# A change to a kernel

A Trainium2 kernel in raw Bass for eight cores. Each change is traced through the code before it is run; then its result is given, and at the end why.

## The inputs

From the reference program:

~~~python
kernel_name = 'mk_seq_postln_d1_jaxref_1024_4c9ab9'
def setup_inputs(seed: int = 0):
    np.random.seed(seed)
    _w = jnp.asarray
    def _L0_attn_setup():
        import jax, jax.numpy as jnp
        import numpy as np
        import math
        B, T, C = (2, 2048, 1024)
        H, L = (16, 64)
        DH = C // H
        DHE = DH // 2
        THETA = 10000.0
        def _rope_cache(t, dim):
            inv_freq = 1.0 / THETA ** (jnp.arange(0, dim, 2, dtype=jnp.float32) / dim)
            freqs = jnp.arange(t, dtype=jnp.float32)[:, None] * inv_freq[None, :]
            emb = jnp.concatenate((freqs, freqs), axis=-1)
            return (jnp.cos(emb), jnp.sin(emb))
        def _apply_rope(x, cos, sin):
            x1 = x[..., 0::2]
            x2 = x[..., 1::2]
            rot = jnp.stack((-x2, x1), axis=-1).reshape(x.shape)
            return x * cos[None, None] + rot * sin[None, None]
        key = jax.random.key(seed)
        ks = jax.random.split(key, 10)
        s = 0.02
        return {'x': jax.random.normal(ks[0], (B, T, C), jnp.float32), 'Wq_down': jax.random.normal(ks[1], (C, H * L), jnp.float32) * s, 'Wk_down': jax.random.normal(ks[2], (C, H * L), jnp.float32) * s, 'Wv_down': jax.random.normal(ks[3], (C, H * L), jnp.float32) * s, 'Wq_up_c': jax.random.normal(ks[4], (L, DHE), jnp.float32) * s, 'Wq_up_e': jax.random.normal(ks[5], (L, DHE), jnp.float32) * s, 'Wk_up_c': jax.random.normal(ks[6], (L, DHE), jnp.float32) * s, 'Wk_up_e': jax.random.normal(ks[7], (L, DHE), jnp.float32) * s, 'Wv_up': jax.random.normal(ks[8], (L, DH), jnp.float32) * s, 'Wc': jax.random.normal(ks[9], (C, C), jnp.float32) * s}
    _L0_attn_in = _L0_attn_setup()
    def _L0_ffn_setup():
        import jax, jax.numpy as jnp
        import numpy as np
        EMB_DIM = 1024
        HIDDEN = int(2 / 3 * 4 * EMB_DIM)
        NUM_EXPERTS = 8
        TOP_K = 2
        B, S = (4, 1024)
        key = jax.random.key(seed)
        ks = jax.random.split(key, 5)
        sc = 1.0 / np.sqrt(EMB_DIM)
        sh = 1.0 / np.sqrt(HIDDEN)
        return {'x': jax.random.normal(ks[0], (B, S, EMB_DIM), dtype=jnp.float32), 'Wg': jax.random.normal(ks[1], (NUM_EXPERTS, EMB_DIM), dtype=jnp.float32) * sc, 'W1': jax.random.normal(ks[2], (NUM_EXPERTS, HIDDEN, EMB_DIM), dtype=jnp.float32) * sc, 'W2': jax.random.normal(ks[3], (NUM_EXPERTS, HIDDEN, EMB_DIM), dtype=jnp.float32) * sc, 'W3': jax.random.normal(ks[4], (NUM_EXPERTS, EMB_DIM, HIDDEN), dtype=jnp.float32) * sh}
    _L0_ffn_in = _L0_ffn_setup()
    _d = {
        "L0_attn_x": _L0_attn_in["x"],
        "L0_attn_Wq_down": _L0_attn_in["Wq_down"],
        "L0_attn_Wk_down": _L0_attn_in["Wk_down"],
        "L0_attn_Wv_down": _L0_attn_in["Wv_down"],
        "L0_attn_Wq_up_c": _L0_attn_in["Wq_up_c"],
        "L0_attn_Wq_up_e": _L0_attn_in["Wq_up_e"],
        "L0_attn_Wk_up_c": _L0_attn_in["Wk_up_c"],
        "L0_attn_Wk_up_e": _L0_attn_in["Wk_up_e"],
        "L0_attn_Wv_up": _L0_attn_in["Wv_up"],
        "L0_attn_Wc": _L0_attn_in["Wc"],
        "L0_ffn_Wg": _L0_ffn_in["Wg"],
        "L0_ffn_W1": _L0_ffn_in["W1"],
        "L0_ffn_W2": _L0_ffn_in["W2"],
        "L0_ffn_W3": _L0_ffn_in["W3"],
    }
    _x0 = _d["L0_attn_x"]
    _d["L0_attn_x"] = jax.random.normal(jax.random.fold_in(jax.random.key(seed), 1), (8, 2048, 1024), dtype=_x0.dtype)
    del _x0
    return _d
~~~

## The kernel

This version passes the check below. Parts that the changes do not touch are left out, as marked.

~~~python
import numpy as np
import concourse.bass as bass
import concourse.mybir as mybir
from concourse.bass_utils import run_bass_kernel_spmd
from contextlib import ExitStack
F32 = mybir.dt.float32
I32 = mybir.dt.int32
BF16 = mybir.dt.bfloat16
AX = mybir.AxisListType.X
ALU = mybir.AluOpType
AF = mybir.ActivationFunctionType
T = 2048
C = 1024
NCT = 8
NH = 16
NPAIR = 8
NTB = 16
NE = 8
NHT = 22
HIDP = 2816
EPS = 1e-5
SCALE = 0.125
CAP = 576
HALF = CAP // 2
CTILES = (128, 128, 128, 128, 64)
NCTL = len(CTILES)
ROWS = 2048
BIG = 4096
RING = 16
OVB = 4
ROOT = float(0x5f3759df)
NU = 32
NW = 64
FOLDS = [(0, 0), (1, 0), (2, 0), (2, 1), (2, 2), (2, 3), (0, 1), (1, 1),
# ... lines 35 to 38 left out
PAIR_SWAP = [i ^ 1 for i in range(32)]
def steps_of(u):
    return 4 * (u // 8 + 1)
# ... lines 42 to 44 left out
NSTEP = STEP0[-1]
def where(g):
    u = 0
    while STEP0[u + 1] <= g:
        u += 1
    return u, g - STEP0[u]
def low(u, kc):
    return max(0, kc - 4 * (u // 8)) * 128
def first_jobs():
    out = [("F", f, h) for f in (0, 1) for h in range(2)] + [("Q", 0, 0), ("K", 0, 0)]
    out += [("F", f, h) for f in range(2, 6) for h in range(2)]
    out += [("V", 0, i) for i in range(4)]
    out += [("F", f, h) for f in (6, 7) for h in range(2)] + [("Q", 1, 0), ("K", 1, 0)]
    return out
def second_jobs():
    return [("F", f, h) for f in range(8, NF0) for h in range(2)]
def output_jobs(w):
    out = []
    if 0 <= w < NW // 2:
        out.append(("W", w, 0))
    if w >= 4 and w % 2 == 0 and (w - 4) // 2 < NTB:
        out.append(("G", (w - 4) // 2, 0))
    if w in (12, 20):
        out.append(("P", (w - 12) // 8, 0))
    if 0 <= w - 2 < NW // 2:
        out.append(("X", w - 2, 0))
    return out
def unit_jobs(u):
    tc, p = u // 8, u % 8
    out = []
    if tc == 0 and p + 2 < NPAIR:
        out += [("F", f, h) for f in (NF0 + 2 * p, NF0 + 2 * p + 1) for h in range(2)]
    if u + 2 < NU:
        out += [("Q", u + 2, 0), ("K", u + 2, 0)]
    if p < 4:
        out.append(("V", 2 * tc + 1, p))
    elif tc < 3:
        out.append(("V", 2 * tc + 2, p - 4))
    return out + output_jobs(u - 8)
BATCHES = [(0, 4), (4, 4), (8, 4), (12, 3), (15, 1)]
NQ = len(BATCHES)
LAST_OF = {t0 + n - 1: q for q, (t0, n) in enumerate(BATCHES)}
LAST_JOBS = [("G", 10, 0), ("W", 24, 0), ("W", 25, 0), ("W", 26, 0), ("X", 22, 0),
             ("X", 23, 0), ("W", 27, 0), ("G", 11, 0), ("W", 28, 0), ("W", 29, 0),
             ("X", 24, 0), ("X", 25, 0), ("W", 30, 0), ("G", 12, 0), ("W", 31, 0),
             ("X", 26, 0), ("X", 27, 0), ("G", 13, 0), ("P", 2, 0), ("X", 28, 0),
             ("X", 29, 0), ("G", 14, 0), ("X", 30, 0), ("X", 31, 0), ("P", 3, 0),
             ("G", 15, 0), ("P", 4, 0), ("N", 0, 0)]
JOBS = {}
BANK = {}
BEFORE = {}
EMPTIED = {}
ORDER = first_jobs() + second_jobs()
for _u in range(NU):
    ORDER += unit_jobs(_u)
_n = {"D": 0, "A": 0}
_in = {}
for _i, _k in enumerate(ORDER + LAST_JOBS):
    _e = "A" if _k[0] in "FVX" else "D"
    _n[_e] += 1
    JOBS[_k] = _i
    EMPTIED[_k] = (_e, _n[_e])
    BANK[_k] = 6 + _i % 2 if _i < len(ORDER) else (_i - len(ORDER)) % 8
    BEFORE[_k] = _in[BANK[_k]] if BANK[_k] in _in else None
    _in[BANK[_k]] = _k
def halves(key):
    return 2 if key[0] in "QKVW" else 1
def chunk_table(u):
    parts = [(k, h) for k in unit_jobs(u) for h in range(halves(k))]
    n = steps_of(u)
    m = len(parts)
    return [parts[s * m // n:(s + 1) * m // n] for s in range(n)]
def _host_consts():
    theta = 10000.0
    inv = 1.0 / theta ** (np.arange(0, 32, 2, dtype=np.float64) / 32.0)
    tt = np.arange(T, dtype=np.float64)[:, None] * inv[None, :]
    emb = np.concatenate([tt, tt], axis=1)
    sign = np.where(np.arange(32) % 2 == 0, -1.0, 1.0)[:, None]
    cs = np.zeros((2, 128, T), dtype=np.float32)
    for base in (0, 64):
        cs[0, base:base + 32, :] = 1.0
        cs[0, base + 32:base + 64, :] = np.cos(emb).T
        cs[1, base + 32:base + 64, :] = np.sin(emb).T * sign
    return np.ascontiguousarray(cs.reshape(2, 128, 4, 512).transpose(2, 1, 0, 3))
def _route_consts():
    rc = np.zeros((128, 16 + 32 + 128), dtype=np.float32)
    rc[:, 0:16] = np.arange(16)[None, :] * 128 + np.arange(128)[:, None]
    rc[:, 16:48] = np.tile(8.0 - np.arange(8), 4)[None, :]
    rc[:, 48:176] = np.triu(np.ones((128, 128)), 1)
    return rc
def build():
    nc = bass.Bass("TRN2", target_bir_lowering=False)
    x_d = nc.dram_tensor("x", [T, C], F32, kind="ExternalInput").ap()
    xT_d = nc.dram_tensor("xT", [C, T], F32, kind="ExternalInput").ap()
    wt_d = [nc.dram_tensor(n, [C, C], F32, kind="ExternalInput").ap()
            for n in ("wqT", "wkT", "wvT")]
    wc_d = nc.dram_tensor("wc", [C, C], F32, kind="ExternalInput").ap()
    bd_d = nc.dram_tensor("bd", [128, 3, 128], F32, kind="ExternalInput").ap()
    wgT_d = nc.dram_tensor("wgT", [C, NE], F32, kind="ExternalInput").ap()
    w12_d = nc.dram_tensor("w12", [NE, NHT, 128, NCT * 256], F32,
                           kind="ExternalInput").ap()
    w12l_d = nc.dram_tensor("w12l", [NE, 128, NCT * 128], F32, kind="ExternalInput").ap()
    w3_d = nc.dram_tensor("w3", [NE, NHT, 128, C], F32, kind="ExternalInput").ap()
    cs_d = nc.dram_tensor("cs", [4, 128, 2, 512], F32, kind="ExternalInput").ap()
    rc_d = nc.dram_tensor("rc", [128, 176], F32, kind="ExternalInput").ap()
    out_d = nc.dram_tensor("out", [T, C], F32, kind="ExternalOutput").ap()
    acc_d = nc.dram_tensor("acc", [T, C], F32, kind="Internal").ap()
    keep_d = nc.dram_tensor("keep", [T, C], F32, kind="Internal").ap()
    xb_d = nc.dram_tensor("xb", [T, C], BF16, kind="Internal").ap()
    meta_d = nc.dram_tensor("meta", [NE * ROWS, 4], I32, kind="Internal").ap()
    es = ExitStack()
    def sem(name):
        return es.enter_context(nc.semaphore(name))
    def at(name, shape, dt, offset):
        return nc.alloc_sbuf_tensor_at(name, shape, dt, offset=offset)
    pS = es.enter_context(nc.psum_tensor("pS", [128, 2048], F32))
    px = [es.enter_context(nc.psum_tensor(f"px{i}", [128, 512], F32))
          for i in range(4)]
    def bank(b, rows=slice(0, 128), lo=0, hi=512):
        if b < 4:
            return pS[rows, b * 512 + lo:b * 512 + hi]
        return px[b - 4][rows, lo:hi]
    def spare(key):
        return BANK[key]
    place = [16512]
    def small(name, shape, dt, width):
        o = place[0]
        place[0] = o + -(-width // 32) * 32
        return at(name, shape, dt, o)
    ident_bf = small("ident_bf", [128, 128], BF16, 256)
    ones_bf = small("ones_bf", [128, 128], BF16, 256)
    cshift = small("cshift", [128, 2], F32, 8)
    nmean = small("nmean", [128, 2], F32, 8)
    rc = small("rc_s", [128, 48], F32, 192)
    stats = small("stats", [128, 2, 2, 6], F32, 96)
    mv = small("mv", [128, 2, 2], F32, 16)
    rstd = small("rstd", [128, 2], F32, 8)
    nmr = small("nmr", [128, 2], F32, 8)
    var = small("var", [128, 2], F32, 8)
    hvar = small("hvar", [128, 2], F32, 8)
    seed = small("seed", [128, 2], I32, 8)
    nt = small("nt", [128, 2], F32, 8)
    ohb = small("ohb", [128, 4, 8], BF16, 64)
    runf = small("runf", [128, 8], F32, 32)
# ... lines 189 to 213 left out
    KT = at("KT", [128, NPAIR, T], BF16, oK)
    V = at("V", [128, NTB, C], BF16, oK + 32768)
# ... lines 216 to 218 left out
    x1b = at("x1b", [128, 2, C], BF16, oR + 40960)
    P = at("P", [128, 4, 2, 512], BF16, oR + 45056)
    QT = at("QT", [128, 3, 512], BF16, oR + 53248)
# ... lines 222 to 226 left out
    def early(name, shape, dt, width):
        o = gap[0]
        gap[0] = o + -(-width // 32) * 32
        return at(name, shape, dt, o)
# ... lines 231 to 276 left out
    s_fill = sem("s_fill")
    s_xr = [sem(f"s_xr{i}") for i in range(2)]
    s_res = sem("s_res")
    s_ln = sem("s_ln")
    s_rs = sem("s_rs")
    s_x1 = sem("s_x1")
    s_xs = [sem(f"s_xs{i}") for i in range(2)]
    s_ch = sem("s_ch")
    s_ge = sem("s_ge")
    s_pl = sem("s_pl")
    s_ms = sem("s_ms")
    s_fl = sem("s_fl")
    s_z = sem("s_z")
# ... lines 290 to 306 left out
    def bc8(ap, n):
        return ap.rearrange("p (j o) -> p j o", o=1).to_broadcast([128, n, 8])
    def rows_of(tb):
        return xlast[:, tb - 14, :] if tb >= 14 else xres[:, tb % 2, :]
    def scores_psum(g):
        o = 1024 * (g % 2)
        return pS[:, o:o + 1024].rearrange("p (h n) -> p h n", h=2)
    def third_psum(k, h):
        rows = CTILES[k % NCTL]
        if rows == 64:
            return bank(4 + 2 * (k % 2), slice(64 * h, 64 * h + 64))
        return bank(4 + 2 * (k % 2) + h)
    def done(key):
        return JOBS[key] + 1
    def emptied_by_dve(key):
        assert EMPTIED[key][0] == "D"
        return EMPTIED[key][1]
    def emptied_by_act(key):
        assert EMPTIED[key][0] == "A"
        return EMPTIED[key][1]
    masked = []
    for g in range(NSTEP):
        u, kc = where(g)
        masked.append((masked[-1] if masked else 0) + (kc >= 4 * (u // 8)))
    IOA = bass.IndirectOffsetOnAxis
    last_token = nc.gpsimd.to_reg(T - 1)
    last_row = nc.gpsimd.to_reg(NE * ROWS - 1)
    with nc.Block() as block:
        @block.gpsimd
        def _(g):
            g.dma_start(out=bd[:], in_=bd_d).then_inc(s_bd, 16)
            def x_load(tc):
                if tc >= 2:
                    g.wait_ge(s_job, max(done(("K", 8 * (tc - 2) + 7, 0)),
                                         done(("V", 2 * (tc - 2) + 1, 3))))
                g.dma_start(out=xT[:, tc % 2, :, :],
                            in_=xT_d[:, tc * 512:(tc + 1) * 512].rearrange(
                                "(c p) t -> p c t", p=128)).then_inc(s_xT[tc % 2], 16)
            def raw_load(f):
                m, p = FOLDS[f]
                if f >= 8:
                    g.wait_ge(s_job, done(("F", f - 8, 1)))
                g.dma_start(out=raw[:, f % 8, :], in_=wt_d[m][p * 128:(p + 1) * 128, :]
                            ).then_inc(s_raw[f % 8], 16)
# ... lines 351 to 353 left out
            g.memset(cshift[:, 0:1], -20.0)
            g.memset(cshift[:, 1:2], EPS).then_inc(s_const, 1)
            for f in range(2, 8):
                raw_load(f)
# ... lines 358 to 379 left out
            def w12_load(j):
                if j >= RING:
                    g.wait_ge(s_h2, j - RING + 1)
                e, ht = j // NHT, j % NHT
                tile = w12s[:, j % RING].rearrange("p ct m h -> p (ct m h)")
                if ht == NHT - 1:
                    g.dma_start(out=tile[:, 0:NCT * 128], in_=w12l_d[e]
                                ).then_inc(s_w12[j % RING], 16)
                else:
                    g.dma_start(out=tile, in_=w12_d[e, ht]).then_inc(s_w12[j % RING], 16)
            def w3_load(e, ht):
                if e > 0 and ht == 0:
                    g.wait_ge(s_w3, NCTL * e)
                g.dma_start(out=w3s[:, ht, :], in_=w3_d[e, ht]
                            ).then_inc(s_w3l[ht // 11], 16)
            def scatter_meta(q):
                t0, n = BATCHES[q]
                if q == 0:
                    g.wait_ge(s_fill, 16)
                g.wait_ge(s_pl, 7 * (q + 1))
                for tb in range(t0, t0 + n):
                    for c in range(2):
                        g.indirect_dma_start(
                            out=meta_d, out_offset=IOA(ap=slot[:, tb, c:c + 1], axis=0),
                            in_=mrow[:, tb, c, :], in_offset=None,
                            bounds_check=last_row, oob_is_err=False
                        ).then_inc(s_ms, 16)
            for u in range(NU):
# ... lines 408 to 411 left out
                if u == 3:
                    g.dma_start(out=wcb[:], in_=wc_d.rearrange("(ct p) f -> p ct f", p=128)
                                ).then_inc(s_wc, 16)
                if p == 7 and tc < 2:
                    x_load(tc + 2)
                if u == 22:
                    scatter_meta(0)
                if u == 30:
                    scatter_meta(1)
                if tc == 3 and p < 7:
                    if p == 0:
                        g.wait_ge(s_job, done(("K", 24, 0)))
                        w12_load(0)
                    g.wait_ge(s_job, done(("K", 25 + p, 0)))
                    w12_load(p + 1)
                    if p == 5:
                        g.wait_ge(s_job, done(("V", 7, 3)))
                        for j in range(8, 12):
                            w12_load(j)
                if u == NU - 1:
                    g.wait_ge(s_job, done(("K", NU - 1, 0)))
                    for j in range(12, RING):
                        w12_load(j)
                for kc in range(4 * tc, steps_of(u)):
                    st = STEP0[u] + kc
                    lo = low(u, kc)
                    blk = P[:, st % 4, :, lo:lo + 128]
# ... lines 439 to 448 left out
            def x_gather(e):
                g.wait_ge(s_mt[e], 16 * 2)
                if e == 0:
                    g.wait_ge(s_z, NCTL)
                else:
                    g.wait_ge(s_tp, 2 * NCTL * e)
                for i, rows in enumerate(CTILES):
                    g.indirect_dma_start(
                        out=xrow[i][0:rows, :], out_offset=None, in_=xb_d,
                        in_offset=IOA(ap=mt[0:rows, e, i, 0:1], axis=0),
                        bounds_check=last_token, oob_is_err=False).then_inc(s_xg[i], 16)
            def acc_gather(e):
                if e > 0:
                    for i in range(3):
                        g.wait_ge(s_as[i], 16 * len(range(i, NCTL * e, 3)))
                for i, rows in enumerate(CTILES):
                    g.indirect_dma_start(
                        out=accg[0:rows, i, :], out_offset=None, in_=acc_d,
                        in_offset=IOA(ap=mt[0:rows, e, i, 0:1], axis=0),
                        bounds_check=last_token, oob_is_err=False).then_inc(s_ag, 16)
            for i in range(2):
                g.wait_ge(s_xs[i], 16 * 3 * NTB // 2)
            x_gather(0)
            g.wait_ge(s_job, done(("X", NW // 2 - 1, 0)))
            g.memset(accg[:], 0.0).then_inc(s_z, 1)
            for ht in range(NHT):
                w3_load(0, ht)
            g.wait_ge(s_z, NCTL + 2)
            acc_gather(0)
            def acc_scatter(e, i):
                k, rows = e * NCTL + i, CTILES[i]
                g.wait_ge(s_r, k + 1)
                g.indirect_dma_start(
                    out=acc_d, out_offset=IOA(ap=mt[0:rows, e, i, 1:2], axis=0),
                    in_=rb[0:rows, k % 3, :], in_offset=None,
                    bounds_check=last_token, oob_is_err=False).then_inc(s_as[k % 3], 16)
            def out_scatter(e, i):
                k, rows = e * NCTL + i, CTILES[i]
                g.wait_ge(s_y, k + 1)
                g.indirect_dma_start(
                    out=out_d, out_offset=IOA(ap=mt[0:rows, e, i, 2:3], axis=0),
                    in_=yb[0:rows, k % 2, :], in_offset=None,
                    bounds_check=last_token, oob_is_err=False).then_inc(s_os[k % 2], 16)
# ... lines 492 to 512 left out
        def _(s):
            def cs_load(tc):
                if tc >= 2:
                    s.wait_ge(s_rp, 4 * 8 * (tc - 1))
                s.dma_start(out=cs[:, tc % 2, :, :], in_=cs_d[tc]
                            ).then_inc(s_cs[tc % 2], 16)
# ... lines 519 to 521 left out
            cs_load(2)
            def x_rows(tb):
                s.dma_start(out=rows_of(tb), in_=x_d[tb * 128:(tb + 1) * 128, :]
                            ).then_inc(s_xr[tb % 2], 16)
            s.wait_ge(s_job, done(("F", len(FOLDS) - 1, 1)))
            x_rows(0)
            x_rows(1)
            for tb in range(NTB):
                rows = slice(tb * 128, (tb + 1) * 128)
                s.wait_ge(s_x1, 2 * tb + 1)
                s.dma_start(out=xb_d[rows, :], in_=x1b[:, tb % 2, :]
                            ).then_inc(s_xs[tb % 2], 16)
                s.wait_ge(s_x1, 2 * tb + 2)
                for dst in (acc_d, keep_d):
                    s.dma_start(out=dst[rows, :], in_=rows_of(tb)
                                ).then_inc(s_xs[tb % 2], 16)
                if tb == 1:
                    cs_load(3)
                if tb + 2 < 14:
                    s.wait_ge(s_xs[tb % 2], 16 * 3 * (tb // 2 + 1))
                    x_rows(tb + 2)
                if tb == 10:
                    s.wait_ge(s_rp, 4 * NU)
                if tb == 10 or tb == 11:
                    s.wait_ge(s_xr[tb % 2], 16 * 7)
                    x_rows(tb + 4)
            s.wait_ge(s_ms, 16 * 2 * NTB)
            for e in range(NE):
                s.dma_start(out=mt[:, e, 0:4, :],
                            in_=meta_d[e * ROWS:e * ROWS + 512, :].rearrange(
                                "(i p) c -> p i c", p=128)).then_inc(s_mt[e], 16)
                s.dma_start(out=mt[0:64, e, 4, :],
                            in_=meta_d[e * ROWS + 512:e * ROWS + CAP, :]
                            ).then_inc(s_mt[e], 16)
        @block.tensor
        def _(t):
            def spare_free(key):
                if BEFORE[key] is not None:
                    who, count = EMPTIED[BEFORE[key]]
                    t.wait_ge(s_jD if who == "D" else s_jA, count)
            def fold(key):
                _, f, h = key
                m, p = FOLDS[f]
                if h == 0:
                    t.wait_ge(s_raw[f % 8], 16 * (f // 8 + 1))
                spare_free(key)
                for ci in range(4):
                    ct = 4 * h + ci
                    mm = t.matmul(bank(spare(key), lo=ci * 128, hi=ci * 128 + 128),
                                  lhsT=raw[:, f % 8, ct * 128:(ct + 1) * 128],
                                  rhs=bd[:, m, :], start=True, stop=True)
                mm.then_inc(s_job, 1)
            def project(key, half):
# ... lines 575 to 577 left out
                if half == 0:
                    spare_free(key)
                    t.wait_ge(s_jA, emptied_by_act(("F", FOLDS.index((m, p)), 1)))
                    t.wait_ge(s_xT[tc % 2], 16 * (tc // 2 + 1))
                for ct in range(4 * half, 4 * half + 4):
# ... lines 583 to 615 left out
                if half == 1:
                    mm.then_inc(s_job, 1)
            def transposed(key):
                _, x, _ = key
                tb, h = x // 2, x % 2
                spare_free(key)
                t.wait_ge(s_x1, 2 * tb + 1)
                for ci in range(4):
                    ct = 4 * h + ci
                    mm = t.matmul(bank(spare(key), lo=ci * 128, hi=ci * 128 + 128),
                                  lhsT=x1b[:, tb % 2, ct * 128:(ct + 1) * 128],
                                  rhs=ident_bf[:], start=True, stop=True)
                mm.then_inc(s_job, 1)
            def gates(key):
                tb = key[1]
                spare_free(key)
                t.wait_ge(s_jA, emptied_by_act(("X", 2 * tb + 1, 0)))
                for ct in range(NCT):
                    mm = t.matmul(bank(spare(key), hi=8), lhsT=x1T[:, ct, :],
                                  rhs=wgb[:, ct, :], start=(ct == 0),
                                  stop=(ct == NCT - 1))
                mm.then_inc(s_job, 1)
# ... lines 638 to 651 left out
            def count(key):
                spare_free(key)
                t.wait_ge(s_pl, 7 * NQ)
                t.matmul(bank(spare(key), hi=8), lhsT=ones_bf[:], rhs=runb[:], start=True,
                         stop=True).then_inc(s_job, 1)
# ... lines 657 to 734 left out
            t.wait_ge(s_E, NSTEP)
            t.wait_ge(s_yc, NU)
            t.wait_ge(s_lz, NU)
            for key in LAST_JOBS:
                for half in range(halves(key)):
# ... lines 740 to 759 left out
            def last_tile(e):
                j = e * NHT + NHT - 1
                t.wait_ge(s_w12[j % RING], 16 * (j // RING + 1))
                t.wait_ge(s_s1, j)
                tile = w12s[:, j % RING].rearrange("p ct m h -> p (ct m h)")
                for ct in range(NCT):
                    for h in range(2):
                        mm = t.matmul(bank(h, hi=HALF),
                                      lhsT=tile[:, ct * 128:(ct + 1) * 128],
                                      rhs=xg[:, e % 2, ct, h * HALF:(h + 1) * HALF],
                                      start=(ct == 0), stop=(ct == NCT - 1))
                mm.then_inc(s_h2, 1)
# ... lines 772 to 819 left out
        def _(v):
            def scale_and_bias(done, o, p, b):
                c = slice(b, b + 1)
                v.wait_ge(done, o)
                v.tensor_scalar_add(var[p, c], mv[p, b, 1:2], EPS).then_inc(done, 1)
                v.wait_ge(done, o + 1)
                v.tensor_scalar(seed[p, c], var[p, c].bitcast(I32), 1, None,
                                op0=ALU.logical_shift_right).then_inc(done, 1)
                v.tensor_scalar_mul(hvar[p, c], var[p, c], -0.5).then_inc(done, 1)
                v.wait_ge(done, o + 3)
                v.tensor_scalar(rstd[p, c].bitcast(I32), seed[p, c], -1.0, ROOT,
# ... lines 831 to 844 left out
            def rotate(key):
                kind, u, _ = key
                tc, p = u // 8, u % 8
                r = 2 * u + "QK".index(kind)
                b = bank(spare(key))
                v.wait_ge(s_job, done(key))
                v.wait_ge(s_cs[tc % 2], 16 * (tc // 2 + 1))
                if r > 0:
                    v.wait_ge(s_rp, 2 * r)
                v.tensor_mul(rt1[:], b, cs[:, tc % 2, 0, :])
                v.stream_shuffle(rt2[:], b, PAIR_SWAP).then_inc(s_jD, 1)
                v.wait_ge(s_jD, emptied_by_dve(key))
                v.tensor_mul(rt2[:], rt2[:], cs[:, tc % 2, 1, :]).then_inc(s_rp, 1)
                v.wait_ge(s_rp, 2 * r + 1)
                if kind == "K":
                    dst = KT[:, p, tc * 512:(tc + 1) * 512]
                else:
                    dst = QT[:, u % 3, :]
                    if u >= 3:
                        v.wait_ge(s_S, STEP0[u - 2])
                v.tensor_add(dst, rt1[:], rt2[:]).then_inc(s_rp, 1)
            def take_y(u):
                v.wait_ge(s_AV, STEP0[u + 1])
                if u == 0:
                    v.wait_ge(s_fill, 16)
                else:
                    v.wait_ge(s_nrm, u)
                v.tensor_copy(ysb[:], bank(4)).then_inc(s_yc, 1)
            def scale_y(u):
                tc, p = u // 8, u % 8
                v.wait_ge(s_yc, u + 1)
                v.wait_ge(s_rz, u + 1)
                if p == 0 and tc == 1:
                    v.wait_ge(s_job, done(("F", len(FOLDS) - 1, 1)))
                if p == 0 and tc >= 2:
                    v.wait_ge(s_job, done(("W", 8 * (tc - 2) + 7, 0)))
                v.tensor_mul(yT[:, tc % 2, p, :], ysb[:], rsum[:]).then_inc(s_nrm, 1)
            def residual(key):
                _, w, _ = key
                tb, fh = w // 2, w % 2
                b = tb % 2
                x = rows_of(tb)
                c = slice(fh * 512, fh * 512 + 512)
                v.wait_ge(s_job, done(key))
                if fh == 0:
                    v.wait_ge(s_xr[b], 16 * (tb // 2 + 1))
                v.tensor_add(x[:, c], bank(spare(key)), x[:, c]).then_inc(s_jD, 1)
                if fh == 1:
                    o = 3 * tb
                    v.wait_ge(s_jD, emptied_by_dve(key))
                    if tb >= 2:
                        v.wait_ge(s_x1, 2 * tb - 2)
                    v.bn_stats(stats[:, b, 0, :], x[:, 0:512])
                    v.bn_stats(stats[:, b, 1, :], x[:, 512:1024]).then_inc(s_ln, 1)
                    v.wait_ge(s_ln, o + 1)
                    v.bn_aggr(mv[:, b, :], stats[:, b, :, :]).then_inc(s_ln, 1)
                    v.wait_ge(s_ln, o + 2)
                    v.tensor_scalar_mul(nmean[:, b:b + 1], mv[:, b, 0:1], -1.0
                                        ).then_inc(s_ln, 1)
            def choose(q):
                t0, n = BATCHES[q]
                o = 15 * q
                rr = rc[:, 16:16 + 8 * n].rearrange("p (j e) -> p j e", e=8)
                v.wait_ge(s_jD, emptied_by_dve(("G", t0 + n - 1, 0)))
                v.reduce_max(m1[:, 0:n], lg[:, 0:n, :], axis=AX).then_inc(s_ch, 1)
                v.wait_ge(s_ch, o + 1)
                v.tensor_tensor(eq[:, 0:n, :], lg[:, 0:n, :], bc8(m1[:, 0:n], n), op=ALU.is_ge).then_inc(s_ch, 1)
                v.wait_ge(s_ch, o + 2)
                v.tensor_mul(wt[:, 0:n, :], eq[:, 0:n, :], rr).then_inc(s_ch, 1)
                v.wait_ge(s_ch, o + 3)
                v.reduce_max(k1[:, 0:n], wt[:, 0:n, :], axis=AX).then_inc(s_ch, 1)
                v.wait_ge(s_ch, o + 4)
                v.tensor_tensor(oh1[:, 0:n, :], wt[:, 0:n, :], bc8(k1[:, 0:n], n), op=ALU.is_equal
                                ).then_inc(s_ch, 1)
                v.wait_ge(s_ch, o + 5)
                v.scalar_tensor_tensor(lg2[:, 0:n, :], in0=oh1[:, 0:n, :], scalar=-1e30, in1=lg[:, 0:n, :],
                                       op0=ALU.mult, op1=ALU.add).then_inc(s_ch, 1)
                v.wait_ge(s_ch, o + 6)
                v.reduce_max(m2[:, 0:n], lg2[:, 0:n, :], axis=AX).then_inc(s_ch, 1)
                v.wait_ge(s_ch, o + 7)
                v.tensor_tensor(eq[:, 0:n, :], lg2[:, 0:n, :], bc8(m2[:, 0:n], n), op=ALU.is_ge).then_inc(s_ch, 1)
                v.wait_ge(s_ch, o + 8)
                v.tensor_mul(wt[:, 0:n, :], eq[:, 0:n, :], rr).then_inc(s_ch, 1)
                v.wait_ge(s_ch, o + 9)
                v.reduce_max(k2[:, 0:n], wt[:, 0:n, :], axis=AX).then_inc(s_ch, 1)
                v.wait_ge(s_ch, o + 10)
                v.tensor_tensor(oh2[:, 0:n, :], wt[:, 0:n, :], bc8(k2[:, 0:n], n), op=ALU.is_equal
                                ).then_inc(s_ch, 1)
                v.wait_ge(s_ch, o + 11)
                v.tensor_sub(gd[:, 0:n], m2[:, 0:n], m1[:, 0:n]).then_inc(s_ch, 1)
                v.tensor_add(ohb[:, 0:n, :], oh1[:, 0:n, :], oh2[:, 0:n, :]).then_inc(s_ch, 1)
                v.tensor_tensor(lo1[:, 0:n], k1[:, 0:n], k2[:, 0:n], op=ALU.is_gt).then_inc(s_ch, 1)
                v.wait_ge(s_ch, o + 14)
                v.scalar_tensor_tensor(ra[:, 0:n], in0=lo1[:, 0:n], scalar=float(BIG),
                                       in1=rc[:, t0:t0 + n], op0=ALU.mult,
                                       op1=ALU.add).then_inc(s_ch, 1)
# ... lines 941 to 978 left out
            def logits(key):
                tb = key[1]
                q = [i for i, (t0, n) in enumerate(BATCHES) if t0 <= tb < t0 + n][0]
                v.wait_ge(s_job, done(key))
                if tb == BATCHES[q][0] and q > 0:
                    v.wait_ge(s_ch, 15 * q)
                v.tensor_copy(lg[:, tb - BATCHES[q][0], :], bank(spare(key), hi=8)
                              ).then_inc(s_jD, 1)
# ... lines 987 to 990 left out
            for key in first_jobs():
                if key[0] in "QK":
                    rotate(key)
            for u in range(NU):
                if u > 0:
                    take_y(u - 1)
                if u in (19, 27):
                    choose((u - 19) // 8)
                for key in unit_jobs(u):
                    if key[0] in "QK":
                        rotate(key)
                    if key[0] == "Q":
                        if u > 0:
                            scale_y(u - 1)
                    elif key[0] == "W":
                        if u + 2 >= NU:
                            scale_y(u - 1)
                        residual(key)
                    elif key[0] == "G":
                        logits(key)
                    elif key[0] == "P":
                        place_tokens(key[1])
            take_y(NU - 1)
            scale_y(NU - 1)
            for key in LAST_JOBS:
                if key[0] == "W":
                    residual(key)
                elif key[0] == "G":
                    logits(key)
                    if key[1] in LAST_OF:
                        choose(LAST_OF[key[1]])
                elif key[0] == "P":
                    place_tokens(key[1])
# ... lines 1024 to 1031 left out
            def gated(e, ht):
                j = e * NHT + ht
                v.wait_ge(s_s1, j + 1)
                v.wait_ge(s_h2, j + 1)
                if ht == 0 and e > 0:
                    v.wait_ge(s_w3, NCTL * e)
                p, o = (slice(0, 128), 1024) if ht < NHT - 1 else (slice(64, 128), 0)
                v.tensor_mul(hidden[p, ht, :].rearrange("p (b n) -> p b n", b=2),
                             s1b[p, j % 2, :].rearrange("p (b n) -> p b n", b=2),
                             pS[p, o:o + 1024].rearrange("p (b n) -> p b n", b=2)
                             [:, :, 0:HALF]).then_inc(s_hg, 1)
# ... lines 1043 to 1057 left out
            def moments(e, i):
                k, p = e * NCTL + i, slice(0, CTILES[i])
                b = k % 2
                v.wait_ge(s_r, k + 1)
                if k >= 2:
                    v.wait_ge(s_y, k - 1)
                v.bn_stats(stats[p, b, 0, :], rb[p, k % 3, 0:512])
                v.bn_stats(stats[p, b, 1, :], rb[p, k % 3, 512:1024]).then_inc(s_fs, 1)
                v.wait_ge(s_fs, 13 * k + 1)
                v.bn_aggr(mv[p, b, :], stats[p, b, :, :]).then_inc(s_fs, 1)
                scale_and_bias(s_fs, 13 * k + 2, p, b)
            for e in range(NE):
# ... lines 1070 to 1079 left out
        def _(a):
            def emptied(key):
                kind, i, h = key
                b = bank(spare(key))
                quarters = b.rearrange("p (c q) -> p c q", c=4)
                a.wait_ge(s_job, done(key))
                if kind == "F":
                    m, p = FOLDS[i]
                    if m < 2:
                        dst = wf[:, p, m, 4 * h:4 * h + 4, :]
                    else:
                        dst = wv[:, 4 * h:4 * h + 4, p * 128:(p + 1) * 128]
                    a.activation(dst, quarters, AF.Identity, scale=(SCALE, 1.0, 1.0)[m]
                                 ).then_inc(s_jA, 1)
                elif kind == "V":
                    tc, hh = i // 2, i % 2
                    a.activation(V[:, 4 * tc + h, hh * 512:(hh + 1) * 512], b, AF.Identity
                                 ).then_inc(s_jA, 1)
                else:
                    hx = i % 2
                    a.activation(x1T[:, 4 * hx:4 * hx + 4, :], quarters, AF.Identity
                                 ).then_inc(s_jA, 1)
            def log_sums(u):
                a.wait_ge(s_AV, STEP0[u + 1])
                if u > 0:
                    a.wait_ge(s_nrm, u)
                a.activation(rsum[:], bank(5), AF.Ln).then_inc(s_lz, 1)
            def invert_sums(u):
                a.wait_ge(s_lz, u + 1)
                a.activation(rsum[:], rsum[:], AF.Exp, scale=-1.0).then_inc(s_rz, 1)
            def normalized(tb):
                b = tb % 2
                c = slice(b, b + 1)
                x = rows_of(tb)
                a.wait_ge(s_ln, 3 * tb + 3)
                if tb >= 2:
                    a.wait_ge(s_xs[b], 16 * 3 * (tb // 2))
                    a.wait_ge(s_job, done(("X", 2 * (tb - 2) + 1, 0)))
                a.activation(var[:, c], mv[:, b, 1:2], AF.Ln, bias=cshift[:, 1:2]
                             ).then_inc(s_rs, 1)
                a.wait_ge(s_rs, 3 * tb + 1)
                a.activation(rstd[:, c], var[:, c], AF.Exp, scale=-0.5).then_inc(s_rs, 1)
                a.wait_ge(s_rs, 3 * tb + 2)
                a.activation(nmr[:, c], nmean[:, c], AF.Identity, scale=rstd[:, c]
                             ).then_inc(s_rs, 1)
                a.wait_ge(s_rs, 3 * tb + 3)
                a.activation(x1b[:, b, :], x, AF.Identity, bias=nmr[:, c],
                             scale=rstd[:, c]).then_inc(s_x1, 1)
                a.wait_ge(s_x1, 2 * tb + 1)
                a.activation(x, x, AF.Identity, bias=nmr[:, c], scale=rstd[:, c]
                             ).then_inc(s_x1, 1)
            def gate_exp(q):
                a.wait_ge(s_ch, 15 * q + 12)
                n = BATCHES[q][1]
                a.activation(gx[:, 0:n], gd[:, 0:n], AF.Exp).then_inc(s_ge, 1)
            def after_step(st):
                u, kc = where(st)
                for key, half in chunk_table(u)[kc]:
                    if key[0] in "FVX" and half == halves(key) - 1:
                        emptied(key)
            a.wait_ge(s_const, 1)
            a.activation(var[:, 0:1], cshift[:, 0:1], AF.Exp)
            for key in first_jobs() + second_jobs():
                if key[0] in "FV":
                    emptied(key)
            for st in range(NSTEP):
                u, kc = where(st)
                lo = low(u, kc)
                a.wait_ge(s_S, st + 1)
                if st >= 4:
                    a.wait_ge(s_AV, st - 3)
                a.activation(P[:, st % 4, :, lo:512], scores_psum(st)[:, :, lo:512],
                             AF.Exp, bias=cshift[:, 0:1]).then_inc(s_E, 1)
                if st >= 2:
                    after_step(st - 2)
                if kc == 1 and u > 0:
                    log_sums(u - 1)
                if kc == 2 and u > 0:
                    invert_sums(u - 1)
                if kc == 3:
                    w = u - 8
                    if w >= 2 and w % 2 == 0:
                        normalized((w - 2) // 2)
                    if w in (12, 20):
                        gate_exp((w - 12) // 8)
            after_step(NSTEP - 2)
            after_step(NSTEP - 1)
            log_sums(NU - 1)
            invert_sums(NU - 1)
            for key in LAST_JOBS:
                if key[0] == "X":
                    if key[1] % 2 == 0:
                        normalized(key[1] // 2)
                    emptied(key)
                if key in (("X", 27, 0), ("X", 31, 0)):
                    gate_exp(2 + (key[1] - 27) // 4)
            gate_exp(NQ - 1)
            def rows_copied(e, i):
                rows = CTILES[i]
                n = e * NCTL + i
                for h in range(2):
                    a.wait_ge(s_tp, 2 * n + h + 1)
                    a.activation(xg[:, e % 2, 4 * h:4 * h + 4, i * 128:i * 128 + rows],
                                 bank(4 + 2 * (i % 2) + h, hi=4 * rows).rearrange(
                                     "p (c q) -> p c q", c=4),
                                 AF.Identity).then_inc(s_xc, 1)
            def silu(e, ht):
                j = e * NHT + ht
                if ht < NHT - 1:
                    a.wait_ge(s_h1, (NHT - 1) * e + ht + 1)
                    p, p1 = slice(0, 128), slice(0, 128)
                else:
                    a.wait_ge(s_h2, j + 1)
                    p, p1 = slice(64, 128), slice(0, 64)
# ... lines 1194 to 1198 left out
            def out_rows(e, i):
                k, p = e * NCTL + i, slice(0, CTILES[i])
                b = k % 2
                a.wait_ge(s_fs, 13 * k + 13)
                if k >= 2:
                    a.wait_ge(s_os[b], 16 * (k // 2))
                a.activation(yb[p, b, :], rb[p, k % 3, :], AF.Identity,
                             bias=nmr[p, b:b + 1], scale=rstd[p, b:b + 1]
                             ).then_inc(s_y, 1)
# ... lines 1208 to 1222 left out
    def landed(n):
        nc.sync.wait_ge(s_gen, 16 * n)
        nc.sync.sem_clear(s_gen)
        nc.all_engine_barrier()
    def landed_gpsimd(n):
        nc.gpsimd.wait_ge(s_geg, 16 * n)
        nc.gpsimd.dma_reset(range(s_geg.num, s_geg.num + 1))
        nc.gpsimd.sem_clear(s_geg)
        nc.all_engine_barrier()
# ... lines 1232 to 1349 left out
_CACHE = {}
def kernel(**inputs):
    def A(name):
        return np.ascontiguousarray(np.asarray(inputs[name], dtype=np.float32))
# ... lines 1354 to 1369 left out
    rows = np.concatenate([np.arange(2688), 2752 + np.arange(42)])
# ... lines 1371 to 1397 left out
~~~

## The check

Each version is built for the chip and then run in the instruction-level simulator with its race detector on. The run must end, and the outputs must be finite and agree with the reference within bounds. A version can fail by a data race, a semaphore race, a deadlock, NaN or inf, wrong values, a read of memory that it has not written, or a refusal by the build. The simulator fills memory that was never written with NaN and refuses most reads of bytes that still belong to an earlier tile.

## Change 1, to the kernel above

~~~diff
--- before.py
+++ after.py
@@ -69,9 +69,30 @@
     if 0 <= w - 2 < NW // 2:
         out.append(("X", w - 2, 0))
     return out
+THIRD_QUARTER = [
+    [("G", 6, 0), ("W", 16, 0), ("W", 17, 0), ("X", 14, 0)],
+    [("X", 15, 0), ("W", 18, 0), ("W", 19, 0), ("G", 7, 0), ("X", 16, 0)],
+    [("X", 17, 0), ("W", 20, 0), ("W", 21, 0), ("G", 8, 0), ("X", 18, 0)],
+    [("X", 19, 0), ("W", 22, 0), ("W", 23, 0), ("G", 9, 0), ("X", 20, 0), ("P", 1, 0)],
+    [("X", 21, 0), ("G", 10, 0), ("X", 22, 0)],
+    [("X", 23, 0)],
+    [("G", 11, 0)],
+    [("P", 2, 0)],
+]
+NORM_UNIT = {}
+for _tb in range(8):
+    NORM_UNIT[2 * _tb + 10] = _tb
+for _tb in range(8, 12):
+    NORM_UNIT[_tb + 17] = _tb
 def unit_jobs(u):
     tc, p = u // 8, u % 8
     out = []
+    if tc == 3:
+        if u + 2 < NU:
+            out += [("Q", u + 2, 0), ("K", u + 2, 0)]
+        if p < 4:
+            out.append(("V", 2 * tc + 1, p))
+        return out + THIRD_QUARTER[p]
     if tc == 0 and p + 2 < NPAIR:
         out += [("F", f, h) for f in (NF0 + 2 * p, NF0 + 2 * p + 1) for h in range(2)]
     if u + 2 < NU:
@@ -84,12 +105,15 @@
 BATCHES = [(0, 4), (4, 4), (8, 4), (12, 3), (15, 1)]
 NQ = len(BATCHES)
 LAST_OF = {t0 + n - 1: q for q, (t0, n) in enumerate(BATCHES)}
-LAST_JOBS = [("G", 10, 0), ("W", 24, 0), ("W", 25, 0), ("W", 26, 0), ("X", 22, 0),
-             ("X", 23, 0), ("W", 27, 0), ("G", 11, 0), ("W", 28, 0), ("W", 29, 0),
-             ("X", 24, 0), ("X", 25, 0), ("W", 30, 0), ("G", 12, 0), ("W", 31, 0),
-             ("X", 26, 0), ("X", 27, 0), ("G", 13, 0), ("P", 2, 0), ("X", 28, 0),
+LAST_JOBS = [("W", 24, 0), ("W", 25, 0), ("W", 26, 0), ("W", 27, 0), ("W", 28, 0),
+             ("X", 24, 0), ("X", 25, 0), ("W", 29, 0), ("W", 30, 0), ("G", 12, 0),
+             ("X", 26, 0), ("X", 27, 0), ("W", 31, 0), ("G", 13, 0), ("X", 28, 0),
              ("X", 29, 0), ("G", 14, 0), ("X", 30, 0), ("X", 31, 0), ("P", 3, 0),
              ("G", 15, 0), ("P", 4, 0), ("N", 0, 0)]
+def rounded(tb):
+    return 2 * tb + 1 if tb < 12 else 24 + tb - 11
+def kept(tb):
+    return 2 * tb + 2 if tb < 12 else 28 + tb - 11
 JOBS = {}
 BANK = {}
 BEFORE = {}
@@ -178,8 +202,8 @@
     rc = small("rc_s", [128, 48], F32, 192)
     stats = small("stats", [128, 2, 2, 6], F32, 96)
     mv = small("mv", [128, 2, 2], F32, 16)
-    rstd = small("rstd", [128, 2], F32, 8)
-    nmr = small("nmr", [128, 2], F32, 8)
+    rstd = small("rstd", [128, 4], F32, 16)
+    nmr = small("nmr", [128, 4], F32, 16)
     var = small("var", [128, 2], F32, 8)
     hvar = small("hvar", [128, 2], F32, 8)
     seed = small("seed", [128, 2], I32, 8)
@@ -280,6 +304,7 @@
     s_ln = sem("s_ln")
     s_rs = sem("s_rs")
     s_x1 = sem("s_x1")
+    s_xb = [sem(f"s_xb{i}") for i in range(2)]
     s_xs = [sem(f"s_xs{i}") for i in range(2)]
     s_ch = sem("s_ch")
     s_ge = sem("s_ge")
@@ -416,7 +441,7 @@
                     x_load(tc + 2)
                 if u == 22:
                     scatter_meta(0)
-                if u == 30:
+                if u == 28:
                     scatter_meta(1)
                 if tc == 3 and p < 7:
                     if p == 0:
@@ -467,9 +492,11 @@
                         in_offset=IOA(ap=mt[0:rows, e, i, 0:1], axis=0),
                         bounds_check=last_token, oob_is_err=False).then_inc(s_ag, 16)
             for i in range(2):
-                g.wait_ge(s_xs[i], 16 * 3 * NTB // 2)
+                g.wait_ge(s_xb[i], 16 * NTB // 2)
             x_gather(0)
             g.wait_ge(s_job, done(("X", NW // 2 - 1, 0)))
+            for i in range(2):
+                g.wait_ge(s_xs[i], 16 * 2 * NTB // 2)
             g.memset(accg[:], 0.0).then_inc(s_z, 1)
             for ht in range(NHT):
                 w3_load(0, ht)
@@ -526,25 +553,31 @@
             s.wait_ge(s_job, done(("F", len(FOLDS) - 1, 1)))
             x_rows(0)
             x_rows(1)
-            for tb in range(NTB):
-                rows = slice(tb * 128, (tb + 1) * 128)
-                s.wait_ge(s_x1, 2 * tb + 1)
-                s.dma_start(out=xb_d[rows, :], in_=x1b[:, tb % 2, :]
-                            ).then_inc(s_xs[tb % 2], 16)
-                s.wait_ge(s_x1, 2 * tb + 2)
+            def store_rounded(tb):
+                s.wait_ge(s_x1, rounded(tb))
+                s.dma_start(out=xb_d[tb * 128:(tb + 1) * 128, :], in_=x1b[:, tb % 2, :]
+                            ).then_inc(s_xb[tb % 2], 16)
+            def store_kept(tb):
+                s.wait_ge(s_x1, kept(tb))
                 for dst in (acc_d, keep_d):
-                    s.dma_start(out=dst[rows, :], in_=rows_of(tb)
+                    s.dma_start(out=dst[tb * 128:(tb + 1) * 128, :], in_=rows_of(tb)
                                 ).then_inc(s_xs[tb % 2], 16)
+            for tb in range(12):
+                store_rounded(tb)
+                store_kept(tb)
                 if tb == 1:
                     cs_load(3)
-                if tb + 2 < 14:
-                    s.wait_ge(s_xs[tb % 2], 16 * 3 * (tb // 2 + 1))
-                    x_rows(tb + 2)
+                s.wait_ge(s_xs[tb % 2], 16 * 2 * (tb // 2 + 1))
+                x_rows(tb + 2)
                 if tb == 10:
                     s.wait_ge(s_rp, 4 * NU)
                 if tb == 10 or tb == 11:
                     s.wait_ge(s_xr[tb % 2], 16 * 7)
                     x_rows(tb + 4)
+            for tb in range(12, NTB):
+                store_rounded(tb)
+            for tb in range(12, NTB):
+                store_kept(tb)
             s.wait_ge(s_ms, 16 * 2 * NTB)
             for e in range(NE):
                 s.dma_start(out=mt[:, e, 0:4, :],
@@ -619,7 +652,7 @@
                 _, x, _ = key
                 tb, h = x // 2, x % 2
                 spare_free(key)
-                t.wait_ge(s_x1, 2 * tb + 1)
+                t.wait_ge(s_x1, rounded(tb))
                 for ci in range(4):
                     ct = 4 * h + ci
                     mm = t.matmul(bank(spare(key), lo=ci * 128, hi=ci * 128 + 128),
@@ -893,7 +926,7 @@
                     o = 3 * tb
                     v.wait_ge(s_jD, emptied_by_dve(key))
                     if tb >= 2:
-                        v.wait_ge(s_x1, 2 * tb - 2)
+                        v.wait_ge(s_x1, rounded(tb - 2))
                     v.bn_stats(stats[:, b, 0, :], x[:, 0:512])
                     v.bn_stats(stats[:, b, 1, :], x[:, 512:1024]).then_inc(s_ln, 1)
                     v.wait_ge(s_ln, o + 1)
@@ -994,8 +1027,10 @@
             for u in range(NU):
                 if u > 0:
                     take_y(u - 1)
-                if u in (19, 27):
-                    choose((u - 19) // 8)
+                if u in (19, 26, 31):
+                    choose((19, 26, 31).index(u))
+                if u + 2 >= NU:
+                    scale_y(u - 1)
                 for key in unit_jobs(u):
                     if key[0] in "QK":
                         rotate(key)
@@ -1003,8 +1038,6 @@
                         if u > 0:
                             scale_y(u - 1)
                     elif key[0] == "W":
-                        if u + 2 >= NU:
-                            scale_y(u - 1)
                         residual(key)
                     elif key[0] == "G":
                         logits(key)
@@ -1107,25 +1140,27 @@
             def invert_sums(u):
                 a.wait_ge(s_lz, u + 1)
                 a.activation(rsum[:], rsum[:], AF.Exp, scale=-1.0).then_inc(s_rz, 1)
-            def normalized(tb):
-                b = tb % 2
-                c = slice(b, b + 1)
-                x = rows_of(tb)
+            def x1_rounded(tb):
+                b, c = tb % 2, slice(tb % 4, tb % 4 + 1)
+                cb = slice(b, b + 1)
                 a.wait_ge(s_ln, 3 * tb + 3)
                 if tb >= 2:
-                    a.wait_ge(s_xs[b], 16 * 3 * (tb // 2))
+                    a.wait_ge(s_xb[b], 16 * (tb // 2))
                     a.wait_ge(s_job, done(("X", 2 * (tb - 2) + 1, 0)))
-                a.activation(var[:, c], mv[:, b, 1:2], AF.Ln, bias=cshift[:, 1:2]
+                a.activation(var[:, cb], mv[:, b, 1:2], AF.Ln, bias=cshift[:, 1:2]
                              ).then_inc(s_rs, 1)
                 a.wait_ge(s_rs, 3 * tb + 1)
-                a.activation(rstd[:, c], var[:, c], AF.Exp, scale=-0.5).then_inc(s_rs, 1)
+                a.activation(rstd[:, c], var[:, cb], AF.Exp, scale=-0.5).then_inc(s_rs, 1)
                 a.wait_ge(s_rs, 3 * tb + 2)
-                a.activation(nmr[:, c], nmean[:, c], AF.Identity, scale=rstd[:, c]
+                a.activation(nmr[:, c], nmean[:, cb], AF.Identity, scale=rstd[:, c]
                              ).then_inc(s_rs, 1)
                 a.wait_ge(s_rs, 3 * tb + 3)
-                a.activation(x1b[:, b, :], x, AF.Identity, bias=nmr[:, c],
+                a.activation(x1b[:, b, :], rows_of(tb), AF.Identity, bias=nmr[:, c],
                              scale=rstd[:, c]).then_inc(s_x1, 1)
-                a.wait_ge(s_x1, 2 * tb + 1)
+            def x1_kept(tb):
+                c = slice(tb % 4, tb % 4 + 1)
+                x = rows_of(tb)
+                a.wait_ge(s_x1, rounded(tb))
                 a.activation(x, x, AF.Identity, bias=nmr[:, c], scale=rstd[:, c]
                              ).then_inc(s_x1, 1)
             def gate_exp(q):
@@ -1157,11 +1192,13 @@
                 if kc == 2 and u > 0:
                     invert_sums(u - 1)
                 if kc == 3:
-                    w = u - 8
-                    if w >= 2 and w % 2 == 0:
-                        normalized((w - 2) // 2)
-                    if w in (12, 20):
-                        gate_exp((w - 12) // 8)
+                    if u in NORM_UNIT:
+                        x1_rounded(NORM_UNIT[u])
+                        x1_kept(NORM_UNIT[u])
+                    if u in (20, 27):
+                        gate_exp((u - 20) // 7)
+                if kc == 8 and u == NU - 1:
+                    gate_exp(2)
             after_step(NSTEP - 2)
             after_step(NSTEP - 1)
             log_sums(NU - 1)
@@ -1169,11 +1206,13 @@
             for key in LAST_JOBS:
                 if key[0] == "X":
                     if key[1] % 2 == 0:
-                        normalized(key[1] // 2)
+                        x1_rounded(key[1] // 2)
                     emptied(key)
-                if key in (("X", 27, 0), ("X", 31, 0)):
-                    gate_exp(2 + (key[1] - 27) // 4)
-            gate_exp(NQ - 1)
+            for q in range(3, NQ):
+                gate_exp(q)
+                if q == 3:
+                    for tb in range(12, NTB):
+                        x1_kept(tb)
             def rows_copied(e, i):
                 rows = CTILES[i]
                 n = e * NCTL + i
~~~

### Trace

1. The hunks, in order.
   - `THIRD_QUARTER` and `NORM_UNIT` are new, and `unit_jobs` takes the table for tc = 3. This changes ORDER, JOBS, BANK, BEFORE and EMPTIED.
   - LAST_JOBS shrinks from 28 to 23 entries. `rounded(tb)` and `kept(tb)` give s_x1 values.
   - `rstd` and `nmr` grow to [128, 4]. Semaphores `s_xb[0..1]` are new.
   - gpsimd: `scatter_meta(1)` moves to u = 28. x_gather(0) waits on s_xb, and s_xs is waited before the accg memset.
   - sync: stores are split. x1b raises s_xb; x raises s_xs twice per tb.
   - tensor: `transposed` waits `rounded(tb)`. vector: `residual` waits `rounded(tb - 2)`, choose runs at u = 19, 26, 31, and scale_y moves ahead of the jobs for u ≥ 30.
   - scalar: `normalized` splits in two, and the gate_exp positions move.

2. Is every job present once? For w 0..15, `output_jobs` gives W0–15, G0–5, P0, X0–13. The table adds W16–23, G6–11, X14–23, P1, P2. LAST_JOBS adds W24–31, X24–31, G12–15, P3, P4, N. Nothing is missing or doubled.

3. x1T has one buffer, so G(t) must lie between X(2t+1) and X(2t+2). Unit 24 has G6 then X14; unit 25 has X15, G7, X16; unit 28 has X21, G10, X22; G11 in unit 30 precedes X24. The tail has X25, G12, X26, and later X31, G15. ACT's `a.wait_ge(s_job, done(key))` for the next X covers G's reads, since MATMULs complete in program order.

4. s_x1 values. ACT raises it twice per tb for tb 0..11, reaching 24. The tail runs x1_rounded(12..15), giving 25..28 (`24 + tb - 11`). Then x1_kept(12..15) gives 29..32 (`28 + tb - 11`). Both helpers agree with the increments.

5. Are the norms early enough? NORM_UNIT is 10, 12, …, 24 for tb 0..7, then 25..28 for tb 8..11. tb 8 needs W17 (unit 24) and X13 (unit 23). tb 9 needs W19 and X15 (unit 25). tb 11 needs W23 and X19 (unit 27). X14 is the last of 12 parts in unit 24, hence chunk 15; X16 is part 12 of 13 in unit 25, chunk 15; X22 is part 6 of 7, chunk 15. All come after kc 3, where the norm is issued. No cycle there.

6. mv, stats and nmean have two slots. DVE's rewrite for tb waits `rounded(tb - 2)`, an increment made after ACT read mv and nmean. x1_kept reads only x, rstd and nmr. For tb 12..15 the delayed kept passes use slots 0..3, all distinct. Each tile is 16 bytes inside the same 32-byte padding, so no address moves.

7. x1b reuse: `a.wait_ge(s_xb[b], 16 * (tb // 2))` is the store of tb−2, and the X wait covers the PE. The s_xb increments are one per tb. Reload of xres: sync waits s_xs[tb%2] ≥ 32·(tb//2+1), and two DMAs per tb give exactly that. The loop ends at tb = 11 and loads 13; rows 14 and 15 load at tb 10 and 11, behind s_xr ≥ 112 = seven loads per parity. Final totals are s_xb 128 and s_xs 256, equal to `16 * NTB // 2` and `16 * 2 * NTB // 2`. At most full totals are awaited where DMAs share a semaphore.

8. Could sync block the middle? At tb = 10 it waits s_rp ≥ 128, reached with K31 in unit 29. Until then only the tb 11 stores are held. Norm 11 in unit 28 needs s_xb[1] ≥ 80, the store of tb 9. Norm 13 in the tail needs 96. No circle.

9. Routing. choose(1) at u = 26 needs G7 (unit 25); choose(2) at u = 31 needs G11 (unit 30). G8 in unit 26 waits s_ch ≥ 30, issued earlier by choose(1). gate_exp(1) at u = 27 follows choose(1), and P1 is in unit 27. gate_exp(2) at kc 8 of unit 31 needs s_ch ≥ 42. DVE reaches it after take_y(30), which needs finished AV of unit 30 and s_nrm 30. scale_y(30) follows choose(2) and needs invert_sums(30), issued at kc 2, before ACT blocks. P2 sits in chunk 15 of unit 31. The order closes.

10. scale_y calls: units 1..29 contain a Q, giving 0..28; u = 30 and 31 call it explicitly for 29 and 30; the tail calls 31. Once each.

11. `scatter_meta(1)` at u = 28 waits s_pl ≥ 14. P1 is in unit 27, chunk 15, and its inputs precede unit 28. gpsimd holds only unit 28's masks meanwhile, needed from kc 12. It cannot starve P1.

12. Tail. x1_rounded(12) needs W25, x1_rounded(13) W27, x1_rounded(14) W29, x1_rounded(15) W31. DVE's W31 waits rounded(13) = 26, and ACT gives that at X26, index 10, before W31 at 12. gate_exp(3) needs choose(3) after G14; ACT gets there after X31, while P3 follows X31 on the PE. The kept passes then precede gate_exp(4), which only P4 needs. No deadlock.

13. Tail banks: G15, P4 and N now sit in banks 4, 5 and 6; before, N used bank 3. Could the expert phase's transposes reach bank 6 before N is read? `count` makes the PE wait s_pl ≥ 35, covering G15 and P4. For N, the reader and the waits in rows_transposed are left out, so no race is shown.

14. x_gather(0) no longer waits for the x stores, which may still run while xrow and xg are written. xb_d itself is complete by s_xb ≥ 128. accg's memset, the w3 loads and acc_gather remain behind s_xs ≥ 256, so acc_d is complete before it is gathered. Whether xrow, xg or hidden share bytes with xres or xlast stands in left-out placement lines, so nothing can be claimed.

15. Weighing: every printed count, order and slot closes. The riskiest new accesses are the delayed x1_kept and its stores. The four statistics slots close the first and `g.wait_ge(s_xs[i], 16 * 2 * NTB // 2)` closes accg. What remains is a possible data race through hidden placement or through N in bank 6, neither visible. The forecast is a pass.

Verdict before the run: it passes the check (chance of passing: 73 in 100).

### Result

The version passed the check. It also gave the right result on a Trainium2 chip.

## Why change 1 passed

A near version deadlocked:

~~~text
DeadlockException: Deadlock detected!
simulate(): machine quiescent with 5 timeline(s) still parked — deadlock:
  Core 0: DVE waits for an instruction of its own.
  The program has branches, so an instruction said to be still to come may never run.
  Core 0: DVE is stuck at I-15581 (EventSemaphore, just before kernel.py:905): s_nrm (Sem126) is 29 and must be >= 30. DVE I-15645 (TensorTensor, kernel.py:914) would add 1, but comes 64 instructions after this wait, on the same engine.
[cut]
~~~

From that version to this one (the hunks that bear on the fault; 4 others are left out):

~~~diff
--- before.py
+++ after.py
@@ -1028,6 +1028,8 @@
                 if u > 0:
                     take_y(u - 1)
-                if u in (19, 27, 31):
-                    choose((19, 27, 31).index(u))
+                if u in (19, 26, 31):
+                    choose((19, 26, 31).index(u))
+                if u + 2 >= NU:
+                    scale_y(u - 1)
                 for key in unit_jobs(u):
                     if key[0] in "QK":
@@ -1037,6 +1039,4 @@
                             scale_y(u - 1)
                     elif key[0] == "W":
-                        if u + 2 >= NU:
-                            scale_y(u - 1)
                         residual(key)
                     elif key[0] == "G":
~~~

The easiest place to break is `scale_y` in units 30 and 31. It raises `s_nrm` once per unit, and `take_y(u)` waits for `s_nrm` ≥ u. Units 1 to 29 contain a `Q` job and issue `scale_y(0)` to `scale_y(28)`, so `s_nrm` reaches 29. Units 30 and 31 have no `Q`. In the kernel before the change each had one `W` job (`W` 22 and `W` 23), whose branch made the call. The new table leaves them only `("G", 11, 0)` and `("P", 2, 0)`. The added `if u + 2 >= NU: scale_y(u - 1)`, placed before the job loop, issues `scale_y(29)` and `scale_y(30)` whatever the jobs are. The tail issues `scale_y(31)`.

The near version kept the call inside `elif key[0] == "W":`, so it never ran in those two units. DVE reached `take_y(30)` in unit 31 and stopped: "s_nrm (Sem126) is 29 and must be >= 30". The increment that the message names, I-15645, 64 instructions later on the same engine, is likely the tail's `scale_y(31)`.

The deciding rule comes from the code and the message: an in-order engine cannot meet a wait with its own later increment. The Trainium skill's page "DVE: scalar operands, raw-bit mode, write accounting and state across instructions" calls the DVE's queue one in-order queue.

The trace in hindsight. The forecast was right. Step 10 decided it by counting `scale_y` calls: 0..28 from units with a `Q`, 29 and 30 explicit, 31 in the tail. Step 9 tied this to `s_nrm` 30. Two steps say "only" too strongly, without effect on the forecast. In step 8 the wait on `s_rp` at tb = 10 also holds the loads of rows 13, 14 and 15. In step 11 `scatter_meta(1)` also holds the `w12_load(p + 1)` of unit 28. Steps 13 and 14 rested on left-out lines: the reader of `N`, `rows_transposed`, and the placement of `xrow`, `xg` and `xres`. The simulator pass shows no race reported there, and the chip run gave the right result, which does not by itself prove that no such race is possible. The trace did not follow the expert phase's reuse of `rstd` and `nmr` slots 0 and 1 after the delayed `x1_kept`; no fault was reported there.

To carry over. When a job table is rearranged, list every call that hangs on a job's kind, such as `scale_y` under `W`, and recount its calls per unit against each wait on the semaphore that it raises.
